# A change to a kernel

A Trainium2 kernel in raw Bass. Each change is traced through the code before it is run; then its result is given, and at the end why.

## The inputs

The reference program's inputs, by name, type and shape:

~~~text
x: float32 [2048, 256]
adj: float32 [2048, 2048]
L0_gnn_weight: float32 [256, 256]
L0_gnn_bias: float32 [256]
L0_gnn_node_w: float32 [256, 1]
L0_gnn_edge_w: float32 [256, 256]
L1_gnn_W_sa: float32 [256, 256]
L1_gnn_a_sa: float32 [1, 512]
L1_gnn_W_gcnb: float32 [256, 256]
L1_gnn_b_gcnb: float32 [256]
L1_gnn_Wa: float32 [1, 512]
L1_gnn_ba: float32 [1]
L1_gnn_Wb: float32 [1, 512]
L1_gnn_bb: float32 [1]
L2_gnn_weight: float32 [256, 256]
L3_gnn_W1: float32 [256, 512]
L3_gnn_b1: float32 [512]
L3_gnn_W2: float32 [512, 512]
L3_gnn_b2: float32 [512]
L3_gnn_W3: float32 [512, 256]
L3_gnn_b3: float32 [256]
~~~

## The kernel

This version passes the check below. Parts that the changes do not touch are left out, as marked.

~~~python
from contextlib import ExitStack
import numpy as np
import concourse.bass as bass
from concourse import mybir
F32 = mybir.dt.float32
F32R = mybir.dt.float32r
BF16 = mybir.dt.bfloat16
F16 = mybir.dt.float16
ALU = mybir.AluOpType
ACT = mybir.ActivationFunctionType
AX_X = mybir.AxisListType.X
RMAX = bass.bass_isa.ReduceOp.max
RADD = bass.bass_isa.ReduceOp.add
HI, LO = 0, 1
class Chain:
    def __init__(self, eng, sem):
        self.eng, self.sem, self.base, self.n = eng, sem, 0, 0
    def link(self, ins):
        ins.then_inc(self.sem, 1)
        self.n += 1
        self.eng.wait_ge(self.sem, self.base + self.n)
    def enter(self, i, per_round):
        self.start, self.per_round = self.base + self.n, per_round
        self.base, self.n = i * per_round + self.start, 0
    def leave(self, rounds):
        assert self.n == self.per_round, (self.n, self.per_round)
        self.base, self.n = self.start + rounds * self.per_round, 0
def wait_from(eng, sem, value):
    if not isinstance(value, int) or value > 0:
        eng.wait_ge(sem, value)
def pause(eng, turns):
    eng.sem_inc(turns, 1)
def tile(tensor, t):
    return tensor[:, bass.ds(t, 1), :].rearrange("p a d -> p (a d)")
def build(nc, x_in, adj_in, w0_in, b0_in, node_in, edge_in, wsa_in, asa_in, wg_in, bg_in,
          wa_in, ba_in, wb_in, bb_in, wl2_in, W1_in, b1_in, W2_in, b2_in, W3_in, b3_in, out):
    N, D = x_in.shape
    HID = W1_in.shape[1]
    P = 128
    T = N // P
    KD = D // P
    KH = HID // P
    CB = 512
    B = N // CB
    TB = CB // P
    HALF = N // 2
    BIG = 2.0 ** 53
    FAR = 1.0e38
    EPS = 1e-5
    SLOPE = 0.01
    XS = 2048.0
    TOP = 16384.0
    RE = 6
    DEEP = RE // 2
    AB = 4
    ROOMED = (4, 5)
    PRODUCTS, BOUND, SPLIT = 6, 8, 9
    PAIRS = T // 2
    G_BANK = (6, 7, 4, 5)
    AGG_TILES = (4, 3, 3, 2, 2, 2)
    AHEAD = 3
    STORED = T - TB
    ORDER = [t for k in range(TB) for t in (STORED + k, 3 * k, 3 * k + 1, 3 * k + 2)]
    ROW_BANK = (2, 3, 0, 1)
    P0 = [(what, b, f) for what, b in (("turn", 0), ("turn", 1), ("h", 0), ("turn", 2), ("h", 1), ("turn", 3), ("h", 2),
                                       ("h", 3)) for f in range(KD)]
    P0_SUP = len(P0)
    P0_GROUPS = P0_SUP + T
    TURNS, GROUP, KEPT = T // 2, 4 * KD * P, 3
    LATER_LOADED = {10: 4}
    PLACES = 75
    SUMMED = {t: t - 2 if t < TB - 1 else t - 3 for t in range(2, T) if t != TB - 1}
    HIGH_ROUND = {T - 4: range(0, 2), T - 3: range(2, 6), T - 2: range(6, 10)}
    TURN_BANK = (4, 5, 6, 6, 6, 7, 6, 6)
    AGG_EARLY = 8
    AGG_FIRST = (2, 2, 1, 1, 1, 1)
    assert HID == CB and N == 2 * 8 * P
    def kept_banks(t):
        return range(max(TB, t + 1) // TB, B) if t < T - 1 else ()
    def banks_kept(t, last):
        return sum(len(kept_banks(r)) for r in range(t)) + sum(c <= last for c in kept_banks(t))
    def kept_places():
        until, first_at = [0] * PLACES, {}
        for r in range(T - 1):
            for c in kept_banks(r):
                tiles = range(max(TB * c, r + 1), TB * c + TB)
                at = next(s for s in range(PLACES) if len(until[s:s + len(tiles)]) == len(tiles)
                          and all(last <= r for last in until[s:s + len(tiles)]))
                until[at:at + len(tiles)] = tiles
                first_at[r, c] = at
        return first_at
    KEPT_FIRST = kept_places()
    assert [KEPT_FIRST[0, c] for c in range(1, B)] == [TB * c - TB for c in range(1, B)]
    def kept_at(t, c):
        return KEPT_FIRST[t, c // TB] + c - max(c // TB * TB, t + 1)
    def adj_slot(t):
        return t if t < AB else AB + ROOMED.index(t) if t in ROOMED else (t - 2) % AB
    def adj_signals(t):
        return 16 * sum(adj_slot(r) == adj_slot(t) for r in range(t + 1))
    def w_tiles(w):
        return w.rearrange("(k p) n -> p k n", p=P)
    def vec_row(v):
        return v.rearrange("(a n) -> a n", a=1).to_broadcast([P, v.shape[0]])
    ctx = ExitStack()
    with ctx:
        def sb(stack, name, shape, dt=F32):
            return stack.enter_context(nc.sbuf_tensor(name, shape, dt))
        def pair(stack, name, shape, dt=F32R):
            return [sb(stack, name + n, shape, dt) for n in ("_hi", "_lo")]
        def sem(name):
            return ctx.enter_context(nc.semaphore(name))
        before = ExitStack()
# ... lines 113 to 116 left out
        before = ExitStack()
# ... lines 118 to 123 left out
        before = ExitStack()
        adjb = sb(before, "adjb", [P, AB, N], BF16)
        before.close()
        x16 = sb(ctx, "x16", [P, 2, T, D], F16)
# ... lines 128 to 148 left out
        ROOM_B = KD * (2 * D + 6)
        adjf = sb(ctx, "adjf", [P, ROOM_B + KD * (D + 4) + 2 * D])
        room = adjf[:, :]
        def in_room(first, *shape):
            flat = room[:, first:first + int(np.prod(shape))]
            return flat.rearrange("p (a b) -> p a b", a=shape[0]) if len(shape) == 2 else flat
# ... lines 155 to 160 left out
        ROW_AT = {t: t % 2 if t >= 2 * TB else 0 for t in range(TB, T)}
        def rows_at(k, last):
            return sum(ROW_AT[t] == k for t in range(TB, last + 1))
# ... lines 164 to 183 left out
        Z = sb(lay0, "Z", [P, T])
# ... lines 185 to 194 left out
        def PT(part, t):
            return turned_2[:, part, :, :] if t % 3 == 2 else turned[:, t % 3 * 2 + part, :, :]
# ... lines 197 to 200 left out
        agg = pair(lay123, "agg", [P, KD, CB])
        lay1 = ExitStack()
        H = pair(lay1, "H", [P, T, D + 2])
# ... lines 204 to 209 left out
        es = pair(main1, "es", [P, RE, CB])
# ... lines 211 to 228 left out
        F = sb(w3, "F", [P, T, D])
# ... lines 230 to 232 left out
        wls = pair(wl2, "wls", [P, KD, D])
        wl2.close()
        G = sb(lay23, "G", [P, T + AHEAD, HID])
        lay23.close()
        lay123.close()
        ps = ctx.enter_context(nc.psum_tensor("ps", [P, 8, CB], F32))
        def bank(n, cols=CB):
            return ps[:, n, 0:cols]
        def agg_bank(layer, b, f):
            return 4 + f + (2 * (b % 2) if layer else 0)
        def bank16(n):
            return ps[:, n, :].bitcast(F16)
        def turned16(t, part, k):
            q = (t % 2 * 2 + part) * KD + k
            return xT16[:, t // 2 % KEPT, q * P:(q + 1) * P]
        def adj_row(t):
            return rowb[ROOMED.index(t)] if t in ROOMED else adjb[:, adj_slot(t), :]
        def adj(b, jt):
            return adjT[:, bass.ds(b, 1), jt, :].rearrange("p a c -> p (a c)")
        def g16(t, part, c0=0, cols=HID):
            slot = t if t < STORED else t + AHEAD
            return G[:, slot, :].bitcast(F16)[:, part * HID + c0:part * HID + c0 + cols]
# ... lines 255 to 271 left out
        row_landed, row_turned = ([sem(f"{name}{k}") for k in range(2)] for name in ("row_landed", "row_turned"))
        fill_ready, exp_done = sem("fill_ready"), sem("exp_done")
        p_hi, p_lo, sup_hi, sup_lo = sem("p_hi"), sem("p_lo"), sem("sup_hi"), sem("sup_lo")
        PT_landed = [sem(f"PT_landed{part}") for part in (HI, LO)]
        pv_mm, pv_read, xb_ready = sem("pv_mm"), sem("pv_read"), sem("xb_ready")
        y_normed = sem("y_normed")
        var_ready, rstd_ready = sem("var_ready"), sem("rstd_ready")
        turns = sem("turns")
        act_own, dve_own, pool_own = sem("act_own"), sem("dve_own"), sem("pool_own")
        l1_done, l2_done = sem("l1_done"), sem("l2_done")
        h1_done, h2_done = sem("h1_done"), sem("h2_done")
        conv_hi, conv_lo = sem("conv_hi"), sem("conv_lo")
        agg_mm, agg_hi, agg_lo = sem("agg_mm"), sem("agg_hi"), sem("agg_lo")
        wsmax_ready, wsmax_all, w16_ready = sem("wsmax_ready"), sem("wsmax_all"), sem("w16_ready")
        t16_mm, t16_read, sl_mm, sl_read = sem("t16_mm"), sem("t16_read"), sem("sl_mm"), sem("sl_read")
        ex_made = sem("ex_made")
        p1_mm, p1_hi, p1_lo, ex_ready = sem("p1_mm"), sem("p1_hi"), sem("p1_lo"), sem("ex_ready")
        w_exp, H_ready = sem("w_exp"), sem("H_ready")
        tm_ready, ef_ready, es_lo, e_used = sem("tm_ready"), sem("ef_ready"), sem("es_lo"), sem("e_used")
        g_mm, g_ev, gate_tanh, gate_ready = sem("g_mm"), sem("g_ev"), sem("gate_tanh"), sem("gate_ready")
        gated_ready, z_ready, sig_ready = sem("gated_ready"), sem("z_ready"), sem("sig_ready")
        dinv_ready, dsc_ready = sem("dinv_ready"), sem("dsc_ready")
        diag_added, diag_gone = sem("diag_added"), sem("diag_gone")
        o2_mm, relu_ready, y2_ready = sem("o2_mm"), sem("relu_ready"), sem("y2_ready")
        h_mm, h_f, h_lo = sem("h_mm"), sem("h_f"), sem("h_lo")
# ... lines 297 to 302 left out
        CREDITS = {"act": ((h_f, 2), (r_copied, 2), (relu_ready, TB)), "dve": ((h_lo, 2), (r_maxed, 2), (y2_ready, 2))}
# ... lines 304 to 306 left out
        def _(sp):
# ... lines 308 to 319 left out
            def turn_adj(t):
                sp.wait_ge(adj_landed[t], 16)
                sp.dma_start_transpose(adjT[:, 0, :, t * P:(t + 1) * P], adjb[:, t, :]).then_inc(adjT_landed[t], 16)
            def turn_later(t):
                k = ROW_AT[t]
                sp.wait_ge(row_landed[k], 16 * rows_at(k, t))
                sp.dma_start_transpose(adjT[:, t // TB, :, t % TB * P:(t % TB + 1) * P], rowb[k]) \
                    .then_inc(row_turned[k], 16)
            def turn_p(t, part):
                sp.wait_ge((p_hi, p_lo)[part], 2 * t + 2)
                wait_from(sp, pv_mm, t - 2)
                sp.dma_start_transpose(PT(part, t), (ph, pl)[part][:, :]).then_inc(PT_landed[part], 16)
# ... lines 332 to 364 left out
        def _(pool):
# ... lines 366 to 374 left out
            def norm_factor(m, u):
                pool.wait_ge(var_ready, m + 1)
                own.link(nc.gpsimd.tensor_tensor(rstd[:, u, 0:1], mv[:, u, 1:2], epsc[:, :], ALU.add))
                nc.gpsimd.tensor_tensor(rstd[:, u, 1:2], rstd[:, u, 0:1], mhalf[:, 0:1], ALU.pow) \
                    .then_inc(rstd_ready, 1)
            def bias_x(t, u, used):
                wait_from(pool, used, t - 1)
                nc.gpsimd.tensor_tensor(xb[:, u, :], tile(x, t), brow[:, :], ALU.add).then_inc(xb_ready, 1)
            def place_row0():
                pool.wait_ge(s_kept, banks_kept(1, -1))
                pool.wait_ge(p0_mm, P0_GROUPS)
                for c in range(1, B):
                    nc.gpsimd.tensor_copy(kept[:, TB * c - TB:TB * c, :].rearrange("p a b -> p (a b)"),
                                          em[:, 1, c * CB:c * CB + CB]).then_inc(row0_placed, 1)
            def load_adj(t):
                slot = adj_slot(t)
                if t > ROOMED[-1]:
                    if t < 2 * AB + 2:
                        pool.wait_ge(adjT_landed[slot], 16)
                        pool.wait_ge(fill_ready, t - AB - 1)
                    else:
                        pool.wait_ge(fill_ready, t - AB + 1)
                nc.gpsimd.dma_start(adj_row(t), adj_in[t * P:(t + 1) * P, :]).then_inc(adj_landed[slot], 16)
            def load_weights():
                pool.wait_ge(fill_ready, ROOMED[-1] + 1)
                nc.gpsimd.dma_start(wsx[:, :, 0:D], w_tiles(wsa_in)).then_inc(wt1_landed, 16)
                nc.gpsimd.dma_start(arow, asa_in.to_broadcast([P, 2 * D])).then_inc(wt1_landed, 16)
                nc.gpsimd.dma_start(wgx[:, :, 0:D], w_tiles(wg_in)).then_inc(wt1_landed, 16)
                for g, w in enumerate((wa_in, wb_in)):
                    cols = w.rearrange("a (s k p) -> p s k a", s=2, p=P)
                    nc.gpsimd.dma_start(wgx[:, :, D + g:D + g + 1], cols[:, 0, :, :]).then_inc(wt1_landed, 16)
                    nc.gpsimd.dma_start(wsx[:, :, D + 2 + g:D + 3 + g], cols[:, 1, :, :]).then_inc(wt1_landed, 16)
            pool.wait_ge(x_first, 16)
            for c in range(B):
# ... lines 409 to 417 left out
            def load_later(t):
                k = ROW_AT[t]
                if t == TB:
                    pool.wait_ge(w16_ready, 1)
                elif rows_at(k, t) == 1:
                    pool.wait_ge(p1_mm, TURNS)
                    pool.wait_ge(w_ready, 2)
                else:
                    pool.wait_ge(row_turned[k], 16 * (rows_at(k, t) - 1))
                nc.gpsimd.dma_start(rowb[k], adj_in[t * P:(t + 1) * P, :]).then_inc(row_landed[k], 16)
            def conv_high(t):
                pool.wait_ge(y_normed, t + 1)
                nc.gpsimd.tensor_scalar(x16[:, 1 - HI, t, :], x[:, t, :], XS, None, ALU.mult).then_inc(conv_hi, 1)
            for t in range(T):
                norm_factor(t, t % 2)
                if t + 2 < T:
                    bias_x(t + 2, t % 2, pv_read)
                if t == 1:
                    load_weights()
                if 2 <= t < T - 2 * AB:
                    load_adj(t + 2 * AB)
                if t in LATER_LOADED:
                    load_later(LATER_LOADED[t])
                if t >= T - 3:
                    conv_high(t)
                if t == T - 3:
                    load_later(TB + 1)
            def own_tile(b, k):
                return adjT[:, b, b * TB + k, k * P:(k + 1) * P]
            def add_diagonal(b):
                pool.wait_ge(tm_ready, 2 * PAIRS * (b + 1))
                pool.wait_ge(agg_mm, KD * (b + 1))
                for k in range(TB):
                    nc.gpsimd.tensor_tensor(own_tile(b, k), own_tile(b, k), identb[:, :], ALU.add).then_inc(diag_added, 1)
            def take_diagonal(b):
                pool.wait_ge(agg_mm, KD * (B + b + 1))
                for k in range(TB):
                    nc.gpsimd.tensor_tensor(own_tile(b, k), own_tile(b, k), identb[:, :], ALU.subtract) \
                        .then_inc(diag_gone, 1)
# ... lines 457 to 500 left out
        def _(pe):
            mm = nc.tensor.matmul
            def project(to, s, cols, w, width, tiles=None):
                tiles = tiles or range(KD)
                for k in tiles:
                    for a, b in ((HI, HI), (HI, LO), (LO, HI)):
                        ins = mm(to, s[a][:, k, cols], w[b][:, k, 0:width],
                                 start=(k == 0 and (a, b) == (HI, HI)),
                                 stop=(k == tiles[-1] and a == LO))
                return ins
# ... lines 511 to 535 left out
            def spread(column, at, done):
                nc.tensor.transpose(ps[:, 4 + at // TB, at % TB * P:(at % TB + 1) * P], column.to_broadcast([P, P]),
                                    ident[:, :]).then_inc(done, 1)
# ... lines 539 to 568 left out
            def weighted(t):
                u = t % 2
                wait_from(pe, pv_read, t - 1)
                for part in (HI, LO):
                    pe.wait_ge(PT_landed[part], 16 * (t + 1))
                for jt in range(T):
                    if t == 0 and jt % TB == 0:
                        pe.wait_ge(sup_lo, jt // TB + 1)
                    for part, c0 in ((HI, 0), (HI, D), (LO, 0)):
                        ins = mm(bank(6 + u, D), PT(part, t)[:, jt, :], sup[:, jt, c0:c0 + D],
                                 start=(jt == 0 and (part, c0) == (HI, 0)), stop=(jt == T - 1 and part == LO))
                ins.then_inc(pv_mm, 1)
# ... lines 581 to 610 left out
            def project16(g):
                if g == 0:
                    pe.wait_ge(w16_ready, 1)
                    pe.wait_ge(e_read, 2 * T)
                if g >= 2:
                    pe.wait_ge(p1_hi, 2 * g - 2)
                    pe.wait_ge(p1_lo, 2 * g - 2)
                    pe.wait_ge(ex_made, g - 1)
                pe.wait_ge(t16_read, g + 1)
                for t in (2 * g, 2 * g + 1):
                    for k in range(KD):
                        for p, q in ((HI, HI), (HI, LO), (LO, HI)):
                            ins = mm(bank(t % 4, D + 4), turned16(t, p, k), w16[:, q, k, :],
                                     start=(k == 0 and (p, q) == (HI, HI)), stop=(k == KD - 1 and p == LO))
                ins.then_inc(p1_mm, 1)
            def left_row(b):
                pe.wait_ge(ex_made, 2 * b + 2)
                if b == 0:
                    pe.wait_ge(t16_read, 6)
                if b == 2:
                    pe.wait_ge(t16_read, TURNS)
                if b % 2:
                    pe.wait_ge(sl_read, (b + 1) // 2)
                for k in range(TB):
                    ins = nc.tensor.transpose(ps[:, 6 if b == 2 else 7, k * P:(k + 1) * P],
                                              ex[:, b * TB + k, 1:2].to_broadcast([P, P]), ident[:, :])
                ins.then_inc(sl_mm, 1)
            def aggregate_tiles(layer, b, f, jts):
                for jt in jts:
                    if jt == 0:
                        n = layer * B + b
                        if n == B + 1:
                            pe.wait_ge(g_ev, B * TB)
                        else:
                            wait_from(pe, agg_lo, (n - 1 if n <= B else n - 2) * KD + f + 1)
                    if f == 0 and isinstance(b, int) and b == 0:
                        pe.wait_ge(conv_lo, layer * T + jt + 1)
                    for part in (HI, LO):
                        ins = mm(bank(agg_bank(layer, b, f)), x16[:, 1 - part, jt, f * P:(f + 1) * P],
                                 adj(b, jt), start=(jt == 0 and part == HI),
                                 stop=(jt == T - 1 and part == LO))
                    if jt == T - 1:
                        ins.then_inc(agg_mm, 1)
            def aggregate(layer, b, f):
                aggregate_tiles(layer, b, f, range(T))
            def agg_early(*jts):
                for jt in jts:
                    if jt == 0:
                        pe.wait_ge(t16_read, 2)
                        for k in range(AB):
                            pe.wait_ge(adjT_landed[k], 16)
                    for f in range(KD):
                        aggregate_tiles(0, 0, f, (jt,))
# ... lines 664 to 668 left out
            project16(1)
            weighted(T - 1)
            for g in range(1, TURNS - 1):
                turn16(g + 1)
                if g > 1:
                    project16(g)
                agg_early(g - 1)
                if g == 4:
                    left_row(0)
            project16(TURNS - 1)
            agg_early(TURNS - 2, TURNS - 1)
            left_row(1)
            def attend(b, pair):
                pe.wait_ge(es_lo, b * PAIRS + pair + 1)
                for jt in (2 * pair, 2 * pair + 1):
                    for k in range(TB):
                        if jt == 0 and b:
                            pe.wait_ge(z_ready, (b - 1) * TB + k + 1)
                        for p, q in ((HI, HI), (HI, LO), (LO, HI)):
                            ins = mm(bank(k, D + 2), es[p][:, (b * T + jt) % RE, k * P:(k + 1) * P], H[q][:, jt, :],
                                     start=(jt == 0 and (p, q) == (HI, HI)), stop=(jt == T - 1 and p == LO))
                ins.then_inc(e_used, 1)
            def neighbours(b):
                pe.wait_ge(agg_lo, (b + 1) * KD)
                for k in range(TB):
                    project(bank(G_BANK[k], D + 2), agg, slice(k * P, (k + 1) * P), wgs, D + 2).then_inc(g_mm, 1)
            def block1(b):
                first, tiles = (0, AGG_TILES) if b else (AGG_EARLY, AGG_FIRST)
# ... lines 697 to 699 left out
                        pe.wait_ge(row_turned[k], 16 * rows_at(k, b * TB + TB - 1))
                for pair in range(PAIRS):
                    if pair < len(tiles):
                        for jt in range(first, first + tiles[pair]):
                            for f in range(KD):
                                aggregate_tiles(0, b, f, (jt,))
                        first += tiles[pair]
                    if b == 0 and pair == 0:
                        left_row(2)
                        left_row(3)
                        pe.wait_ge(H_ready, 2)
                        pe.wait_ge(p1_lo, T)
                    attend(b, pair)
                    if pair == len(tiles) - 1:
                        if b == 0:
                            pe.wait_ge(sl_read, B)
                        neighbours(b)
            for b in range(B):
                block1(b)
            pe.drain().then_inc(l1_done, 1)
            def out2(b):
                pe.wait_ge(w_ready, 3)
                for k in range(TB):
                    if k == 0:
                        pe.wait_ge(agg_lo, (B + b + 1) * KD)
                    pe.wait_ge(relu_ready, TB + (b - 1) * TB + k + 1)
                    project(bank(k, D), agg, slice(k * P, (k + 1) * P), wls, D).then_inc(o2_mm, 1)
            pe.wait_ge(diag_added, TB)
            for jt in range(T):
                for f in range(KD):
                    aggregate_tiles(1, 0, f, (jt,))
            for b in range(1, B):
                pe.wait_ge(diag_added, TB * (b + 1))
                aggregate(1, b, 0)
                out2(b - 1)
                aggregate(1, b, 1)
            out2(B - 1)
            pe.drain().then_inc(l2_done, 1)
            def hidden1(b):
                pe.wait_ge(agg_lo, (2 * B + b + 1) * KD)
                for o in range(KH):
                    pe.wait_ge(h_f, 2 + b * KH + o - 1)
                    for k in range(KD):
                        for p, q in ((HI, HI), (HI, LO), (LO, HI)):
                            ins = mm(bank(o % 2), W1s[p][:, k, o * P:(o + 1) * P], agg[q][:, k, :],
                                     start=(k == 0 and (p, q) == (HI, HI)), stop=(k == KD - 1 and p == LO))
                    ins.then_inc(h_mm, 1)
            def rows(b, ws, width, last=False, uncounted=0, tiles=range(TB)):
                for k in tiles:
                    n = b * TB + k
# ... lines 750 to 776 left out
            def hidden2(b, o):
                pe.wait_ge(h_f, 2 + (B + b - 1) * KH + o + 1)
                for jt in range(T):
                    for part in (HI, LO):
                        ins = mm(bank(4 + o), g16(jt, part, o * P, P), adj(b, jt),
                                 start=(jt == 0 and part == HI), stop=(jt == T - 1 and part == LO))
                ins.then_inc(h_mm, 1)
# ... lines 784 to 816 left out
            def out3(b, k):
                if not isinstance(b, int):
                    pe.wait_ge(o3_read, TB * b + k - TB + 1)
                for jt in range(T):
                    for part in (HI, LO):
                        ins = mm(bank(k, D), adjT[:, bass.ds(b, 1), jt, k * P:(k + 1) * P].rearrange("p a c -> p (a c)"),
                                 f16[:, jt, part * D:part * D + D], start=(jt == 0 and part == HI),
                                 stop=(jt == T - 1 and part == LO))
                ins.then_inc(o3_mm, 1)
# ... lines 826 to 831 left out
        def _(act):
# ... lines 833 to 836 left out
            def group0(n):
                act.wait_ge(p0_mm, n + 1)
                if n < P0_SUP:
                    what, b, f = P0[n]
                    to = (xT0 if what == "turn" else hT)[HI][:, f, b * CB:(b + 1) * CB]
                    run(to, bank(4 + n % 4), ACT.Copy).then_inc(p0_hi, 1)
                else:
                    run(supf[:, n - P0_SUP, :], bank(4 + n % 4, D), ACT.Copy).then_inc(p0_hi, 1)
            def make_fill(t):
                act.wait_ge(adj_landed[adj_slot(t)], adj_signals(t))
                if t >= 2:
                    act.wait_ge(e_read, 2 * (t - 1))
                run(fill[:, t % 2, :], adj_row(t), ACT.Copy, scale=BIG, bias=-BIG,
                    accum_out=deg[:, t:t + 1]).then_inc(fill_ready, 1)
            def keep_row(t, banks=range(B)):
                for c in (c for c in kept_banks(t) if c in banks):
                    first = max(TB * c, t + 1)
                    act.wait_ge(e_mm, B * t + c + 1)
                    at = kept_at(t, first)
                    to = kept[:, at:at + TB * c + TB - first, :].rearrange("p a b -> p (a b)")
                    run(to if t else em[:, 1, c * CB:c * CB + CB], ps[:, c, (first - TB * c) * P:CB], ACT.Copy) \
                        .then_inc(s_kept, 1)
            def exp_row(t):
                act.wait_ge(e_maxed, t + 1)
                run(em[:, t % 2, :], em[:, t % 2, :], ACT.Exp, bias=negm[:, t:t + 1], accum_out=Z[:, t:t + 1]) \
                    .then_inc(exp_done, 1)
            def p_high(t):
                wait_from(act, PT_landed[HI], 16 * t)
                act.wait_ge(exp_done, t + 1)
                for h in range(2):
                    cols = slice(h * HALF, (h + 1) * HALF)
                    if t:
                        act.wait_ge(p_lo, 2 * t - 1 + h)
                    run(ph[:, cols], em[:, t % 2, cols], ACT.Copy, scale=TOP).then_inc(p_hi, 1)
            for n in range(P0_SUP):
                group0(n)
# ... lines 873 to 882 left out
            def support_high(c):
                part0 = slice(c * T // TB, (c + 1) * T // TB)
                run(sup[:, part0, 0:D], supf[:, part0, :], ACT.Copy, scale=g1[:, 2:3]).then_inc(sup_hi, 1)
            make_fill(1)
            keep_row(1, (1, 2))
# ... lines 888 to 893 left out
                support_high(c)
            def conv_high(tiles):
                for t in tiles:
                    if t == 0:
                        act.wait_ge(fill_ready, T - 2)
                    act.wait_ge(y_normed, t + 1)
                    run(x16[:, 1 - HI, t, :], x[:, t, :], ACT.Copy, scale=XS).then_inc(conv_hi, 1)
            make_fill(2)
            keep_row(2)
            exp_row(1)
            p_high(1)
            for t in range(2, T):
                if t > TB - 1:
                    keep_row(t)
                if t + 1 < T:
                    make_fill(t + 1)
                if t + 1 == TB - 1:
                    keep_row(t + 1)
                exp_row(t)
                p_high(t)
                conv_high(HIGH_ROUND.get(t, ()))
            conv_high(range(10, 12))
            def turned_read(g):
                act.wait_ge(t16_mm, g + 1)
                act.wait_ge(e_read, 2 * T)
                if g >= KEPT:
                    act.wait_ge(p1_mm, g - KEPT + 1)
                run(xT16[:, g % KEPT, :], bank16(TURN_BANK[g]), ACT.Copy).then_inc(t16_read, 1)
            def projected(g):
                act.wait_ge(p1_mm, g + 1)
                two, at = slice(2 * g, 2 * g + 2), 2 * (g % 2)
                own.link(run(vj[:, two, :], ps[:, at:at + 2, D:D + 1], ACT.Exp, scale=gw[:, 4:5]))
                for i in range(2):
                    t = 2 * g + i
                    run(H[HI][:, t, 0:D], bank(at + i, D), ACT.Copy, scale=vj[:, t, :]).then_inc(p1_hi, 1)
            def column(first, last):
                run(H[HI][:, first:last, D:D + 1], vj[:, first:last, :], ACT.Copy).then_inc(H_ready, 1)
            def left_row(b):
                act.wait_ge(sl_mm, b + 1)
                run(slrow[:, b * CB:(b + 1) * CB], bank(6 if b == 2 else 7), ACT.Copy).then_inc(sl_read, 1)
            def agg_high(layer, b, f):
                act.wait_ge(agg_mm, (layer * B + b) * KD + f + 1)
                run(agg[HI][:, f, :], bank(agg_bank(layer, b, f)), ACT.Copy, scale=1.0 / XS).then_inc(agg_hi, 1)
            def edge_exp(b, pair):
                n, s = b * PAIRS + pair, slice(2 * (b * PAIRS + pair) % RE, 2 * (b * PAIRS + pair) % RE + 2)
                act.wait_ge(tm_ready, 2 * (n + 1))
                wait_from(act, e_used, n + 1 - DEEP)
                own.link(run(es[HI][:, s, :], tm[:, s, :], ACT.Exp, scale=SLOPE - 1.0))
                run(tm[:, s, :], tm[:, s, :], ACT.Exp, scale=SLOPE - 1.0).then_inc(ef_ready, 1)
            def gates(b):
                act.wait_ge(g_ev, (b + 1) * TB)
                run(gate[:, :, :], gate[:, :, :], ACT.Tanh, scale=0.5).then_inc(gate_tanh, 1)
            def gated(b):
                act.wait_ge(gate_ready, b + 1)
                for k in range(TB):
                    run(g4[:, k, :], g4[:, k, :], ACT.Copy, scale=gate[:, k, 1:2]).then_inc(gated_ready, 1)
            def sigmoid(b, k):
                m = b * TB + k
                act.wait_ge(z_ready, m + 1)
                own.link(run(z[:, k, :], z[:, k, :], ACT.Tanh, scale=0.5))
                act.wait_ge(y_normed, T + m - 1)
                run(y[:, k % 2, :], z[:, k, :], ACT.Copy, scale=0.5, bias=0.5).then_inc(sig_ready, 1)
            def conv_high(layer, t, scale):
                act.wait_ge(y_normed, layer * T + t + 1)
                run(x16[:, 1 - HI, t, :], x[:, t, :], ACT.Copy, scale=scale).then_inc(conv_hi, 1)
# ... lines 959 to 979 left out
            act.wait_ge(y_normed, T - 3)
            run(x16[:, 1 - HI, T - 4, :], x[:, T - 4, :], ACT.Copy, scale=XS).then_inc(conv_hi, 1)
            projected(0)
            projected(1)
# ... lines 984 to 996 left out
            act.wait_ge(ex_ready, 1)
            run(wi[:, :], ex[:, :, 1], ACT.Exp, scale=SLOPE).then_inc(w_exp, 1)
            edge_exp(0, 2)
            for b in range(B):
# ... lines 1001 to 1010 left out
            act.drain().then_inc(l1_done, 1)
            def relu2(b, tiles=range(TB)):
                for k in tiles:
                    n = b * TB + k
                    act.wait_ge(o2_mm, n + 1)
                    act.wait_ge(y2_ready, 2 + n - 1)
                    run(xb[:, k % 2, :], bank(k, D), ACT.Relu, scale=dinv[:, bass.ds(n, 1)]).then_inc(relu_ready, 1)
            agg_high(1, 0, 0)
            for b in range(1, B):
                agg_high(1, b - 1, 1)
                relu2(b - 1)
                agg_high(1, b, 0)
            agg_high(1, B - 1, 1)
            act.wait_ge(agg_mm, 2 * B * KD)
            for k in range(TB):
                relu2(B - 1, (k,))
                for t in range(3 * k, 3 * k + 3):
                    conv_high(2, t, XS)
            for t in range(T - TB, T):
                conv_high(2, t, XS)
            act.wait_ge(wh_landed, 80)
            for f, s in ((W1f[:, :, :], W1s), (W2f, W2s)):
                run(s[HI][:, :, :], f, ACT.Copy).then_inc(wp_hi, 1)
            act.drain().then_inc(l2_done, 1)
            act.wait_ge(l2_done, 4)
            act.wait_ge(wh_landed, 80)
            def hidden(b, o, frm, bias, scale):
                n = b * KH + o
                act.wait_ge(h_mm, n + 1)
                run(hh[HI][:, o, :], bank(frm), ACT.Relu, bias=bias[:, o:o + 1], scale=scale)
                act.wait_ge(r_maxed, 2 + n - 1)
                run(hf[:, o % 2, :], bank(frm), ACT.Relu, bias=bias[:, o:o + 1], scale=scale).then_inc(h_f, 1)
            def rows(b, to, first, width, tiles=range(TB)):
                for k in tiles:
                    act.wait_ge(r_mm, b * TB + k + 1)
                    run(tile(to, b * TB + k + first), bank(2 + k % 2, width), ACT.Copy).then_inc(r_copied, 1)
            def mid(b):
                for o in range(KH):
                    hidden(b, o, o % 2, b1c, 1.0)
                rows(b, G, AHEAD, HID, range(TB - (b == B - 2)))
# ... lines 1051 to 1060 left out
            for jt in ORDER:
# ... lines 1062 to 1064 left out
                else:
                    if jt >= AHEAD:
                        act.wait_ge(c3_lo, ORDER.index(jt - AHEAD) + 1)
                    frm = G[:, jt + AHEAD, :]
                run(g16(jt, HI), frm, ACT.Copy, scale=g1[:, 2:3]).then_inc(c3_hi, 1)
            act.drain().then_inc(h1_done, 1)
            act.wait_ge(h1_done, 4)
# ... lines 1072 to 1087 left out
        def _(dve):
# ... lines 1089 to 1092 left out
            def split(full, parts):
                own.link(nc.vector.tensor_copy(parts[HI][:, :, :], full))
                own.link(tt(parts[LO][:, :, :], full, parts[HI][:, :, :].bitcast(F32), ALU.subtract))
            def low(to, frm, high):
                return tt(to, frm, high.bitcast(F32), ALU.subtract)
            def normed(m, u, to):
                dve.wait_ge(rstd_ready, m + 1)
                ts(to, y[:, u, :], mv[:, u, 0:1], rstd[:, u, 1:2], ALU.subtract, ALU.mult).then_inc(y_normed, 1)
            def y_free(m):
                dve.wait_ge(y_normed, m - 1)
            def moments(u):
                own.link(nc.vector.bn_stats(stats[:, u, :], y[:, u, :]))
                pause(dve, turns)
                nc.vector.bn_aggr(mv[:, u, :], stats[:, u, :]).then_inc(var_ready, 1)
            dve.wait_ge(we_landed, 16)
            own.link(nc.vector.tensor_copy(wes[HI][:, :, :], we[:, :, :]))
            low(wes[LO][:, :, :], we[:, :, :], wes[HI][:, :, :]).then_inc(we_ready, 1)
            for n, (what, b, f) in enumerate(P0):
                if n == P0_SUP - 2:
                    dve.wait_ge(w0_landed, 48)
                    dve.wait_ge(const_ready, 3)
                    own.link(nc.vector.tensor_copy(w0s[HI][:, :, :], w0x[:, :, :]))
                    low(w0s[LO][:, :, :], w0x[:, :, :], w0s[HI][:, :, :]).then_inc(w_ready, 1)
                dve.wait_ge(p0_hi, n + 1)
                parts, cols = (xT0 if what == "turn" else hT), slice(b * CB, (b + 1) * CB)
                low(parts[LO][:, f, cols], bank(4 + n % 4), parts[HI][:, f, cols]).then_inc(p0_lo, 1)
            def support_scale():
                dve.wait_ge(gmax_ready, 1)
                own.link(nc.vector.reduce_max(g1[:, 1:2], bank(5, P), AX_X))
                own.link(ts(g1[:, 3:4], g1[:, 1:2], 1e-30, 1.0 / TOP, ALU.max, ALU.mult))
                nc.vector.reciprocal(g1[:, 2:3], g1[:, 3:4]).then_inc(scale_ready, 1)
            def masked_max(t, u, h):
                dve.wait_ge(e_mm, B * t + 2 * h + 2)
                wait_from(dve, s_kept, banks_kept(t, 2 * h + 1))
                pause(dve, turns)
                banks = ps[:, 2 * h:2 * h + 2, :].rearrange("p a b -> p (a b)")
                cols = slice(h * HALF, (h + 1) * HALF)
                nc.vector.tensor_tensor_reduce(out=em[:, u, cols], in0=banks, in1=fill[:, t % 2, cols], scale=1.0,
                                               scalar=-3.0e38, op0=ALU.add, op1=ALU.max,
                                               accum_out=mx[:, u, h:h + 1]).then_inc(e_read, 1)
            def p_low(t, u):
                wait_from(dve, PT_landed[LO], 16 * t)
                for h in range(2):
                    dve.wait_ge(p_hi, 2 * t + h + 1)
                    cols = slice(h * HALF, (h + 1) * HALF)
                    stt(pl[:, cols], em[:, u, cols], TOP, ph[:, cols], ALU.mult, ALU.subtract).then_inc(p_lo, 1)
            def final0(t, u):
                dve.wait_ge(exp_done, t + 1)
                own.link(ts(rowf[:, u, 0:1], negm[:, t:t + 1], BIG / 2, nl[:, t:t + 1], ALU.is_lt, ALU.mult))
                own.link(nc.vector.reciprocal(rowf[:, u, 1:2], Z[:, t:t + 1]))
                own.link(tt(rowf[:, u, 2:3], rowf[:, u, 0:1], rowf[:, u, 1:2], ALU.mult))
                dve.wait_ge(pv_mm, t + 1)
                dve.wait_ge(xb_ready, t + 1)
                stt(y[:, u, :], bank(6 + u, D), rowf[:, u, 2:3], xb[:, u, :], ALU.mult, ALU.add).then_inc(pv_read, 1)
                dve.wait_ge(pv_read, t + 1)
                moments(u)
            def maxima(t, u):
                dve.wait_ge(fill_ready, t + 1)
                for h in range(2):
                    if t == 1:
                        dve.wait_ge(row0_placed, 2 * h + 1)
                    masked_max(t, u, h)
                dve.wait_ge(e_read, 2 * t + 2)
                ts(negm[:, t:t + 1], mx[:, u, 0:1], mx[:, u, 1:2], -1.0, ALU.max, ALU.mult).then_inc(e_maxed, 1)
            def weight_products():
                dve.wait_ge(wt1_landed, 7 * 16)
                for k in range(KD):
                    for g, c in ((0, D), (1, 0)):
                        own.link(nc.vector.tensor_tensor_reduce(
                            out=scr, in0=wsx[:, k, 0:D], in1=arow[:, c:c + D], scale=1.0, scalar=0.0,
                            op0=ALU.mult, op1=ALU.add, accum_out=wsx[:, k, D + g:D + g + 1]))
                nc.vector.tensor_reduce(gw[:, 0:1], wsx.rearrange("p a b -> p (a b)"), AX_X, ALU.max,
                                        apply_absolute_value=True).then_inc(wsmax_ready, 1)
            def weight_parts():
                dve.wait_ge(wsmax_all, 1)
                own.link(nc.vector.reduce_max(gw[:, 1:2], bank(4, P), AX_X))
                own.link(ts(gw[:, 3:4], gw[:, 1:2], 1e-30, 1.0 / TOP, ALU.max, ALU.mult))
                own.link(nc.vector.reciprocal(gw[:, 2:3], gw[:, 3:4]))
                own.link(ts(gw[:, 3:4], gw[:, 3:4], 1.0 / XS, None, ALU.mult))
                own.link(ts(gw[:, 4:5], gw[:, 3:4], -SLOPE, None, ALU.mult))
                own.link(ts(w16[:, HI, :, :], wsx, gw[:, 2:3], None, ALU.mult))
                stt(w16[:, LO, :, :], wsx, gw[:, 2:3], w16[:, HI, :, :], ALU.mult, ALU.subtract) \
                    .then_inc(w16_ready, 1)
            def conv_first(tiles):
                for t in tiles:
                    if t == 0:
                        dve.wait_ge(fill_ready, T)
                    dve.wait_ge(conv_hi, t + 1)
                    stt(x16[:, 1 - LO, t, :], x[:, t, :], XS, x16[:, 1 - HI, t, :], ALU.mult, ALU.subtract) \
                        .then_inc(conv_lo, 1)
            def projected(g):
                two, at = slice(2 * g, 2 * g + 2), 2 * (g % 2)
                dve.wait_ge(p1_hi, 2 * g + 2)
                ts(ex[:, two, :], ps[:, at:at + 2, D:D + 4], gw[:, 3:4], None, ALU.mult).then_inc(ex_made, 1)
                for i in range(2):
                    t = 2 * g + i
                    stt(H[LO][:, t, 0:D], bank(at + i, D), vj[:, t, :], H[HI][:, t, 0:D].bitcast(F32),
                        ALU.mult, ALU.subtract).then_inc(p1_lo, 1)
            def round0(t):
                maxima(t, t % 2)
                if t - 1 in SUMMED:
                    m = SUMMED[t - 1]
                    normed(m, m % 2, x[:, m, :])
                p_low(t - 1, (t - 1) % 2)
                if t in SUMMED:
                    final0(SUMMED[t], SUMMED[t] % 2)
# ... lines 1199 to 1216 left out
            def support_low(c):
                part0 = slice(c * T // TB, (c + 1) * T // TB)
                dve.wait_ge(sup_hi, c + 1)
                stt(sup[:, part0, D:2 * D], supf[:, part0, :], g1[:, 2:3], sup[:, part0, 0:D], ALU.mult, ALU.subtract) \
                    .then_inc(sup_lo, 1)
# ... lines 1222 to 1265 left out
            def gate_parts():
                split(wgx, wgs)
                dve.sem_inc(w_ready, 1)
                dve.wait_ge(bias1_landed, 48)
                own.link(tt(ex[:, :, 2:4], ex[:, :, 2:4], bab[:, :, :].to_broadcast([P, T, 2]), ALU.add))
                dve.sem_inc(ex_ready, 1)
                dve.wait_ge(dinv_ready, 1)
                ts(dsc[:, :], dinv[:, :], XS, None, ALU.mult).then_inc(dsc_ready, 1)
                dve.wait_ge(w_exp, 1)
                own.link(ts(wi[:, :], wi[:, :], EPS, None, ALU.mult))
            def agg_low(layer, b, f):
                dve.wait_ge(agg_hi, (layer * B + b) * KD + f + 1)
                stt(agg[LO][:, f, :], bank(agg_bank(layer, b, f)), 1.0 / XS, agg[HI][:, f, :].bitcast(F32),
                    ALU.mult, ALU.subtract).then_inc(agg_lo, 1)
            def edge_scores(b, pair):
                j0 = 2 * pair
                if b and pair == 0:
                    for k in range(2):
                        dve.wait_ge(row_turned[k], 16 * rows_at(k, b * TB + TB - 1))
                own.link(ts(nb[:, :, :], adjT[:, bass.ds(b, 1), j0:j0 + 2, :].rearrange("p a j c -> p (a j) c"), -1.0, -FAR, ALU.add, ALU.mult))
                wait_from(dve, es_lo, b * PAIRS + pair + 1 - DEEP)
                for jt in (j0, j0 + 1):
                    stt(tm[:, (b * T + jt) % RE, :], slrow[:, b * CB:(b + 1) * CB], ex[:, jt, 0:1], nb[:, jt % 2, :],
                        ALU.add, ALU.max).then_inc(tm_ready, 1)
                dve.wait_ge(tm_ready, 2 * (b * PAIRS + pair + 1))
            def edge_low(b, pair):
                n, s = b * PAIRS + pair, slice(2 * (b * PAIRS + pair) % RE, 2 * (b * PAIRS + pair) % RE + 2)
                dve.wait_ge(ef_ready, n + 1)
                wait_from(dve, e_used, n + 1 - DEEP)
                low(es[LO][:, s, :], tm[:, s, :], es[HI][:, s, :]).then_inc(es_lo, 1)
            def neighbours(b):
                for k in range(TB):
                    n = b * TB + k
                    dve.wait_ge(g_mm, n + 1)
                    wait_from(dve, sig_ready, n + 1 - TB)
                    own.link(tt(g4[:, k, :], bank(G_BANK[k], D), brow[:, :], ALU.add))
                    tt(gate[:, k, :], ps[:, G_BANK[k], D:D + 2], tile(ex, n)[:, 2:4], ALU.add).then_inc(g_ev, 1)
            def make_gates(b):
                dve.wait_ge(gate_tanh, b + 1)
                ts(gate[:, :, :], gate[:, :, :], 0.5, 0.5, ALU.mult, ALU.add).then_inc(gate_ready, 1)
# ... lines 1306 to 1318 left out
            def residual(b, k):
                n = b * TB + k
                dve.wait_ge(sig_ready, n + 1)
                own.link(tt(y[:, k % 2, :], y[:, k % 2, :], tile(x, n), ALU.add))
                moments(k % 2)
                if k:
                    normed(T + n - 1, (k - 1) % 2, tile(x, n - 1))
                if k == TB - 1:
                    normed(T + n, k % 2, tile(x, n))
# ... lines 1328 to 1352 left out
            def conv_low(layer, t, scale):
                dve.wait_ge(conv_hi, layer * T + t + 1)
                stt(x16[:, 1 - LO, t, :], x[:, t, :], scale, x16[:, 1 - HI, t, :], ALU.mult, ALU.subtract) \
                    .then_inc(conv_lo, 1)
# ... lines 1357 to 1364 left out
            dve.wait_ge(H_ready, 1)
            low(H[LO][:, :, D:D + 1], vj[:, :, :], H[HI][:, :, D:D + 1]).then_inc(H_ready, 1)
            dve.wait_ge(ex_made, TURNS)
            edge_low(0, 0)
# ... lines 1369 to 1385 left out
            own.link(nc.vector.tensor_copy(wls[HI][:, :, :], wlf[:, :, :]))
            low(wls[LO][:, :, :], wlf[:, :, :], wls[HI][:, :, :]).then_inc(w_ready, 1)
            def block2(b, between=lambda k: None):
                for k in range(TB):
                    n = b * TB + k
                    dve.wait_ge(relu_ready, TB + n + 1)
                    if k >= 2:
                        normed(2 * T + n - 2, k % 2, tile(x, n - 2))
                    y_free(2 * T + n)
                    tt(y[:, k % 2, :], xb[:, k % 2, :], tile(x, n), ALU.add).then_inc(y2_ready, 1)
                    dve.wait_ge(y2_ready, 2 + n + 1)
                    moments(k % 2)
                    between(k)
                for k in (TB - 2, TB - 1):
                    normed(2 * T + b * TB + k, k % 2, tile(x, b * TB + k))
            agg_low(1, 0, 0)
            for b in range(1, B):
                agg_low(1, b - 1, 1)
                block2(b - 1)
                agg_low(1, b, 0)
            agg_low(1, B - 1, 1)
            block2(B - 1, lambda k: [conv_low(2, t, XS) for t in range(3 * k, 3 * k + 3)])
            for t in range(T - TB, T):
                conv_low(2, t, XS)
            for n, (f, s) in enumerate(((W1f[:, :, :], W1s), (W2f, W2s))):
                dve.wait_ge(wp_hi, n + 1)
                low(s[LO][:, :, :], f, s[HI][:, :, :]).then_inc(wp_ready, 1)
            dve.drain().then_inc(l2_done, 1)
            dve.wait_ge(l2_done, 4)
            def weight_bound(i, w):
                nc.vector.tensor_reduce(wm[:, i, 0:1], w.rearrange("p a b -> p (a b)"), AX_X, ALU.max,
                                        apply_absolute_value=True).then_inc(wmax_ready, 1)
            def hidden_low(b, first=0):
                for o in range(KH):
                    n = b * KH + o
                    dve.wait_ge(h_f, 2 + n + 1)
                    low(hh[LO][:, o, :], hf[:, o % 2, :], hh[HI][:, o, :]).then_inc(h_lo, 1)
                    nc.vector.reduce_max(gm[:, bass.ds(n - first, 1)], hf[:, o % 2, :], AX_X).then_inc(r_maxed, 1)
            def bound_scale(n):
                dve.wait_ge(wmax_all, n - 1)
                own.link(ts(wm[:, n - 2, 1:2], wm[:, n - 2, 1:2], HID / TOP, None, ALU.mult))
                dve.wait_ge(r_maxed, 2 + (n - 1) * T)
                nc.vector.reduce_max(g1[:, 0:1], gm[:, :], AX_X).then_inc(tmax_ready, 1)
                dve.wait_ge(gmax_all, n - 1)
                own.link(ts(g1[:, 3:4], g1[:, 1:2], wm[:, n - 2, 1:2], 1e-30, ALU.mult, ALU.max))
                nc.vector.reciprocal(g1[:, 2:3], g1[:, 3:4]).then_inc(scale_ready, 1)
# ... lines 1432 to 1440 left out
            for i, jt in enumerate(ORDER):
                dve.wait_ge(c3_hi, i + 1)
                frm = bank(ROW_BANK[jt - STORED], HID) if jt >= STORED else G[:, jt + AHEAD, :]
                stt(g16(jt, LO), frm, g1[:, 2:3], g16(jt, HI), ALU.mult, ALU.subtract).then_inc(c3_lo, 1)
            dve.drain().then_inc(h1_done, 1)
            hidden_low(B, T)
# ... lines 1447 to 1456 left out
            def final3(t, u):
                at = 4 + t if t < TB else t % TB
                y_free(3 * T + t)
                dve.wait_ge(o3_mm, t + 1)
                dve.wait_ge(xb_ready, T + t + 1)
                stt(y[:, u, :], bank(at, D), g1[:, 3:4], xb[:, u, :], ALU.mult, ALU.add).then_inc(o3_read, 1)
                dve.wait_ge(o3_read, t + 1)
                moments(u)
            def store3(t, u, stored):
                wait_from(dve, o_stored[u], 16 * stored)
                normed(3 * T + t, u, ob[:, u, :])
# ... lines 1468 to 1470 left out
            def pair3(i):
                final3(2 * i, 0)
                store3(2 * i - 1, 1, i - 1)
                final3(2 * i + 1, 1)
                store3(2 * i, 0, i)
# ... lines 1476 to 1479 left out
_INS = ['x', 'adj', 'L0_gnn_weight', 'L0_gnn_bias', 'L0_gnn_node_w', 'L0_gnn_edge_w', 'L1_gnn_W_sa', 'L1_gnn_a_sa',
        'L1_gnn_W_gcnb', 'L1_gnn_b_gcnb', 'L1_gnn_Wa', 'L1_gnn_ba', 'L1_gnn_Wb', 'L1_gnn_bb', 'L2_gnn_weight',
        'L3_gnn_W1', 'L3_gnn_b1', 'L3_gnn_W2', 'L3_gnn_b2', 'L3_gnn_W3', 'L3_gnn_b3']
def kernel(**inputs):
    import concourse.bacc as bacc
    from concourse.bass_utils import run_bass_kernel_spmd
    nc = bacc.Bacc("TRN2", target_bir_lowering=False, num_devices=1)
    arrays, args = {}, []
    for name in _INS:
        a = np.ascontiguousarray(inputs[name])
        arrays[f"in_{name}"] = a
        args.append(nc.dram_tensor(f"in_{name}", a.shape, mybir.dt.from_np(a.dtype), kind="ExternalInput").ap())
    out = nc.dram_tensor("out", inputs["x"].shape, F32, kind="ExternalOutput").ap()
    build(nc, *args, out)
    return run_bass_kernel_spmd(nc, [arrays], core_ids=[0]).results[0]["out"]
~~~

## The check

Each version is built for the chip and then run in the instruction-level simulator with its race detector on. The run must end, and the outputs must be finite and agree with the reference within bounds. A version can fail by a data race, a semaphore race, a deadlock, NaN or inf, wrong values, a read of memory that it has not written, or a refusal by the build. The simulator fills memory that was never written with NaN and refuses most reads of bytes that still belong to an earlier tile.

## Change 1, to the kernel above

~~~diff
--- before.py
+++ after.py
@@ -67,7 +67,7 @@
     P0_SUP = len(P0)
     P0_GROUPS = P0_SUP + T
     TURNS, GROUP, KEPT = T // 2, 4 * KD * P, 3
-    LATER_LOADED = {10: 4}
+    LATER_LOADED = {8: 4}
     PLACES = 75
     SUMMED = {t: t - 2 if t < TB - 1 else t - 3 for t in range(2, T) if t != TB - 1}
     HIGH_ROUND = {T - 4: range(0, 2), T - 3: range(2, 6), T - 2: range(6, 10)}
@@ -281,6 +281,7 @@
         l1_done, l2_done = sem("l1_done"), sem("l2_done")
         h1_done, h2_done = sem("h1_done"), sem("h2_done")
         conv_hi, conv_lo = sem("conv_hi"), sem("conv_lo")
+        half_hi, half_lo = sem("half_hi"), sem("half_lo")
         agg_mm, agg_hi, agg_lo = sem("agg_mm"), sem("agg_hi"), sem("agg_lo")
         wsmax_ready, wsmax_all, w16_ready = sem("wsmax_ready"), sem("wsmax_all"), sem("w16_ready")
         t16_mm, t16_read, sl_mm, sl_read = sem("t16_mm"), sem("t16_read"), sem("sl_mm"), sem("sl_read")
@@ -429,13 +430,13 @@
                 pool.wait_ge(y_normed, t + 1)
                 nc.gpsimd.tensor_scalar(x16[:, 1 - HI, t, :], x[:, t, :], XS, None, ALU.mult).then_inc(conv_hi, 1)
             for t in range(T):
+                if 2 <= t < T - 2 * AB:
+                    load_adj(t + 2 * AB)
                 norm_factor(t, t % 2)
                 if t + 2 < T:
                     bias_x(t + 2, t % 2, pv_read)
                 if t == 1:
                     load_weights()
-                if 2 <= t < T - 2 * AB:
-                    load_adj(t + 2 * AB)
                 if t in LATER_LOADED:
                     load_later(LATER_LOADED[t])
                 if t >= T - 3:
@@ -720,7 +721,10 @@
             def out2(b):
                 pe.wait_ge(w_ready, 3)
                 for k in range(TB):
-                    if k == 0:
+                    if k == 0 and b == B - 1:
+                        pe.wait_ge(agg_lo, (B + b + 1) * KD - 1)
+                        pe.wait_ge(half_lo, 1)
+                    elif k in (0, 2):
                         pe.wait_ge(agg_lo, (B + b + 1) * KD)
                     pe.wait_ge(relu_ready, TB + (b - 1) * TB + k + 1)
                     project(bank(k, D), agg, slice(k * P, (k + 1) * P), wls, D).then_inc(o2_mm, 1)
@@ -903,13 +907,15 @@
             exp_row(1)
             p_high(1)
             for t in range(2, T):
-                if t > TB - 1:
+                if t > TB:
                     keep_row(t)
                 if t + 1 < T:
                     make_fill(t + 1)
                 if t + 1 == TB - 1:
                     keep_row(t + 1)
                 exp_row(t)
+                if t + 1 == TB:
+                    keep_row(t + 1)
                 p_high(t)
                 conv_high(HIGH_ROUND.get(t, ()))
             conv_high(range(10, 12))
@@ -1020,8 +1026,11 @@
                 agg_high(1, b - 1, 1)
                 relu2(b - 1)
                 agg_high(1, b, 0)
-            agg_high(1, B - 1, 1)
             act.wait_ge(agg_mm, 2 * B * KD)
+            for h in range(2):
+                cols = slice(h * CB // 2, (h + 1) * CB // 2)
+                run(agg[HI][:, 1, cols], ps[:, agg_bank(1, B - 1, 1), cols], ACT.Copy, scale=1.0 / XS) \
+                    .then_inc((half_hi, agg_hi)[h], 1)
             for k in range(TB):
                 relu2(B - 1, (k,))
                 for t in range(3 * k, 3 * k + 3):
@@ -1148,6 +1157,8 @@
                 moments(u)
             def maxima(t, u):
                 dve.wait_ge(fill_ready, t + 1)
+                if t == TB:
+                    dve.wait_ge(p_lo, 2 * t - 2)
                 for h in range(2):
                     if t == 1:
                         dve.wait_ge(row0_placed, 2 * h + 1)
@@ -1403,7 +1414,11 @@
                 agg_low(1, b - 1, 1)
                 block2(b - 1)
                 agg_low(1, b, 0)
-            agg_low(1, B - 1, 1)
+            for h in range(2):
+                cols = slice(h * CB // 2, (h + 1) * CB // 2)
+                dve.wait_ge((half_hi, agg_hi)[h], (1, 2 * B * KD)[h])
+                stt(agg[LO][:, 1, cols], ps[:, agg_bank(1, B - 1, 1), cols], 1.0 / XS, agg[HI][:, 1, cols].bitcast(F32),
+                    ALU.mult, ALU.subtract).then_inc((half_lo, agg_lo)[h], 1)
             block2(B - 1, lambda k: [conv_low(2, t, XS) for t in range(3 * k, 3 * k + 3)])
             for t in range(T - TB, T):
                 conv_low(2, t, XS)
~~~

### Trace

1. Hunks, in order. N=2048, T=16, B=4, TB=4, CB=512. KD=2 follows from `agg_bank` and `GROUP` (4·KD·P = 1024 fp16 values, one bank).
- a. `LATER_LOADED` {10:4} becomes {8:4}: `load_later(4)` writes `rowb[0]` two Pool rounds earlier; touches `w16_ready`, `row_landed[0]`.
- b. New semaphores `half_hi`, `half_lo`.
- c. `load_adj(t+8)` moves to the top of Pool round t; touches `adjb`, `fill_ready`, `adjT_landed`.
- d. `out2`: for b=3, k=0 waits `agg_lo`≥15 and `half_lo`≥1; k=2 (every b) waits the full `agg_lo` count.
- e. ACT: `keep_row(4)` moves from the top of round 4 to after `exp_row(3)`; touches `kept`, banks 0-3, `s_kept`.
- f. ACT: `agg_high(1,3,1)` is split into two column halves of one PSUM bank; `half_hi`, then `agg_hi`.
- g. DVE: `maxima(4)` gains a wait `p_lo`≥6.
- h. DVE: `agg_low(1,3,1)` is split likewise; waits `half_hi`/`agg_hi`, increments `half_lo`/`agg_lo`.

2. Hunks f and h, the bank. `agg_bank(1,3,1)` = 4+1+2·(3%2) = 7. ACT waits `agg_mm`≥2·4·2=16, the increment of the last matmul of `aggregate(1,3,1)`, so TensorE has finished bank 7. ACT then issues:
- A0: reads `ps[:,7,0:256]`, writes `agg[HI][:,1,0:256]`, increments `half_hi` to 1.
- A1: reads `ps[:,7,256:512]`, writes `agg[HI][:,1,256:512]`, increments `agg_hi` to 16. No wait stands between A0 and A1.

DVE issues:
- D0: waits `half_hi`≥1, reads `ps[:,7,0:256]` and `agg[HI][:,1,0:256]`, writes `agg[LO][:,1,0:256]`, increments `half_lo`.
- D1: waits `agg_hi`≥16, reads `ps[:,7,256:512]`, increments `agg_lo` to 16.

The `agg_hi` count agrees with the old wait: (1·4+3)·2+1+1 = 16. Operands: one PSUM input per `stt`, SBUF outputs, all starting at partition 0.

3. Is D0 ordered against A1? D0 is released by A0's completion. A1 follows A0 directly on ACT and waits for nothing from DVE, such as `half_lo`. D0's earlier DVE neighbour, `agg_low(1,3,0)`, waits `agg_hi`≥15, which comes from `agg_high(1,3,0)`, before A0. So no chain runs from A1 to D0 or from D0 to A1. Both read bank 7 on all 128 partitions, so all four quadrants, at disjoint columns. In the old code `agg_low` waited `agg_hi`≥16, after ACT's whole read of the bank; that ordering goes with the removed call for the first half. The Trainium skill's page "PSUM — Partial Sum Buffer" states that any two different engines on one bank × quadrant at once raise a collision. It includes a ScalarE read against a VectorE read, and disjoint columns of the bank, and advises guarding by bank, not address. In time the overlap is also the natural one: A1 starts as A0 ends, which is when D0 is released. This is an unordered PSUM bank conflict.

4. Hunk d, SBUF side. For b=3, `project` at k reads `agg[*][:,0:2, k·128:(k+1)·128]`. k=0,1 cover columns 0:256. f=0 is covered by `agg_lo`≥15 (`agg_low(1,3,0)`, ordered after its `agg_hi` 15). f=1 is covered by `half_lo`≥1, where D0 follows A0. k=2,3 cover 256:512 and wait `agg_lo`≥16 from D1, which follows A1. For b=0..2, k=0 waits 10, 12, 14 as before and k=2 repeats a satisfied wait. These matmuls write banks 0-3, away from bank 7. `half_lo` and `half_hi` each get one increment and one wait. Write-after-read on `agg[*][:,1,:]`: `out2(2)` read it before `aggregate(1,3,1)` in TensorE order. The PSUM page states that matmuls complete in program order, so `agg_mm`≥16 closes this.

Deadlock check: `relu2(3,(0,))` waits `o2_mm`≥13, which needs D0 and so A0, and A0 is already issued. No cycle arises.

5. Hunk e, counts. Order of `keep_row` calls after the change: 2, 3 (round 2), 4 (round 3), 5 (round 5, t>4), and so on. The sequence is unchanged, so `s_kept` values match `banks_kept`. `keep_row(4)` has `kept_banks(4)` = range(1,4) and waits `e_mm`≥18..20, now before `p_high(3)`. Can that wait need `p_high(3)`? The row-4 score matmuls are in `scores`, which is left out. On the printed side, `masked_max(3)` (`e_read` up to 8) runs in `round0(3)` before `exp_row(3)` and does not need `p_hi` of row 3. If TensorE placed a `weighted` call needing `p_high(3)` ahead of row 4 there would be a cycle; those lines are not printed.

Destination slots: `kept_places` reuses a slot only when `last <= r`, meaning its reader was a row ≤4 on TensorE, inside the unprinted `scores`.

6. Hunk g. `masked_max(4)` writes `em[:,0,:]`, which `p_low(2)` reads; `p_low(2)` runs in `round0(3)` and brings `p_lo` to 6. Earlier, `s_kept` for row 4 came after `p_high(3)`, which waits `p_lo`≥5 and ≥6, and that carried the ordering. The move removes that chain, and `dve.wait_ge(p_lo, 2*4-2)` restores it on the same engine. ACT's reads of `em[:,0]` in `p_high(2)` precede `p_low(2)` through `p_hi`≥5,6. `fill[:,0]` comes from `make_fill(4)` under `fill_ready`≥5. The hazard closes at the new wait.

7. Hunk c. Round t=2 loads row 10 into slot (10−2)%4=0. It waits `fill_ready`≥7, so `make_fill(6)`, which read row 6 in slot 0, is complete. It now stands before `norm_factor(2)`. `make_fill(6)` sits in ACT round 5 and needs `e_read`≥10 (`maxima(4)`) plus `p_high(4)`, which needs `p_lo`≥8 from `round0(4)`. SUMMED = {2:0, 4:1, 5:2, 6:3, …}: `normed(2)`, the consumer of `rstd_ready`≥3, runs in `round0(6)` after `maxima(6)`, which itself waits `fill_ready`≥7. No cycle.

Middle, t=5: row 13 waits `fill_ready`≥10 (`make_fill(9)`, ACT round 8, needs `round0(7)`); `normed(5)` is in `round0(9)`. `bias_x(t+2)` feeds `final0(t+2)` in round t+5, later still. Last, t=7: row 15 waits 12, with the same margin. The data waits inside `load_adj` are unchanged.

8. Hunk a. `load_later(4)` waits `w16_ready`≥1, unchanged, so the guard on `rowb[0]` against the weight reads stays. Pool now blocks after `norm_factor(8)` and `bias_x(10)` until `weight_parts`. The constants PRODUCTS, BOUND, SPLIT = 6, 8, 9 suggest round 9, but the call sites are left out. If round 9 holds, it needs `norm_factor(5)` to `normed(5)` and `bias_x(6)` for `final0(6)`, all issued before Pool round 8. `norm_factor(8)` itself waits `var_ready`≥9, from `final0(8)` in `round0(11)`, so the new wait would already be met.

9. Weighing. Hunks a, c, d, e and g close on printed waits or rest on unprinted lines that show no fault. The one fault on printed lines is step 3: A1 (ACT read of bank 7, columns 256:512) and D0 (DVE read of bank 7, columns 0:256) have no ordering on any schedule. The bytes are disjoint and both are reads, so values would be right if the check tracked addresses only. The check counts PSUM bank conflicts as races, so the forecast is a data race at the end of layer 2.

Verdict before the run: it fails with a data race (chance of passing: 25 in 100).

### Result

The version failed with a data race.

~~~text
PsumBankConflict: PSUM bank conflict (core 0): DVE READ(ps) and the earlier Activation READ(ps) both use PSUM bank 7, partitions 0-31, and nothing orders them: the earlier instruction is Activation instruction #346 and engine DVE is only synchronized with Activation instructions through #345.
Prior Instruction I-6732 : ACT Activation out=[dt.float32r@agg_hi_set+768:[[1024, 128], [1, 256]]] in=[dt.float32@ps_set+3840:[[4096, 128], [1, 256]], 0, 0.00048828125, 0] func=ActivationFunctionType.Copy  update:S[agg_hi]++1
Current Instruction I-8578 : DVE TensorScalarPtr wait:S[half_hi]>=1 out=[dt.float32r@agg_lo_set+512:[[1024, 128], [1, 256]]] in=[dt.float32@ps_set+3584:[[4096, 128], [1, 256]], 0.00048828125, dt.float32@agg_hi_set+512:[[1024, 128], [1, 256]]] op0=AluOpType.mult reverse0=False op1=AluOpType.subtract reverse1=False apply_transpose=False is_tensor_scalar_addr=False is_scalar_tensor_tensor=True is_tensor_tensor_scan=False negate_second_output=False  update:S[half_lo]++1
~~~

## Trying a fix

Step 3 found this: Activation #346, I-6732, is A1, with output `agg_hi_set+768`; I-8578, waiting `half_hi` >= 1, is D0. DVE knows Activation only through #345. A repair must order A1 after D0; delaying D0 until `agg_hi` would waste the split conversion.

~~~diff
--- before.py
+++ after.py
@@ -1030,4 +1030,6 @@
             for h in range(2):
                 cols = slice(h * CB // 2, (h + 1) * CB // 2)
+                if h:
+                    act.wait_ge(half_lo, 1)
                 run(agg[HI][:, 1, cols], ps[:, agg_bank(1, B - 1, 1), cols], ACT.Copy, scale=1.0 / XS) \
                     .then_inc((half_hi, agg_hi)[h], 1)
~~~

Bank 7 is now read in the order A0, D0, A1, D1, each released by the previous one's semaphore. D0 needs only A0 and earlier work, so the wait adds no cycle, and no count changes. TensorE still starts k=0 on `half_lo`. The moved waits of layer 0 rest partly on unprinted lines, but the report came from layer 2, so a second hidden fault seems unlikely. Chance of passing: 90 in 100.

The patched version passed the check.

The pass confirms that A1's wait on `half_lo` cures the bank 7 fault, though the patched version was not run on a chip. It gives up the overlap of A1 with D0, which was the fault, and keeps the split. The try says that a repair "must order A1 after D0", but either order removes the conflict. Its "would waste the split conversion" is too strong: with D0 behind `agg_hi`, `half_lo` would still release k=0 before D1. Hunks a, c, d, e and g passed together, none tested alone.

## Why change 1 failed

The Trainium skill's page "PSUM — Partial Sum Buffer" decides the case: ScalarE and VectorE must be ordered per bank × quadrant, even for reads of disjoint columns. Before the change, DVE waited for ACT's single read of the whole bank. The same page states that a colliding run ends with error status 1004 and that colliding readers mostly get wrong data, so on a chip the outputs would be at risk whenever the reads overlap (not run).

The trace in hindsight. Step 3 decided it and named the pair that was then reported. Step 1c names `adjT_landed`, but the moved calls load rows 10 to 15, which wait only `fill_ready` and increment `adj_landed`. Step 1e gives banks 0-3 for `keep_row(4)`, but it reads only banks 1 to 3, as the range(1,4) of step 5 has it. Step 1 inferred KD=2; the message's row step of 1024 = KD·CB agrees. Step 5 rested on the left-out `scores`, step 7 partly on the left-out DVE call sites of `round0`, and step 8 on a guess from `SPLIT`. The patched version keeps all three hunks and passed, so the check found no cycle or race in them together, though the guess about round 9 is not thereby shown. The trace named no second fault, and none appeared.

To carry over. When the evacuation of one PSUM bank is split into column halves and pipelined across ScalarE and VectorE, check that each engine's access to that bank × quadrant, read or write, is ordered, one way or the other, against every access by another engine. Disjoint columns and read-only access do not make the overlap safe.
